# A change to a kernel

A Trainium2 kernel in raw Bass. Each change is traced through the code before it is run; then its result is given, and at the end why.

## The inputs

From the reference program:

~~~python
kernel_name = 'mk_cond_resid_d4_seqx_r4_582bd2'
~~~

The reference program's inputs, by name, type and shape:

~~~text
x: float32 [16, 256, 256]
condB_tauraws: float32 [16]
cond_256: float32 [16, 64]
condB_bn2: float32 [16]
cond_1024: float32 [16, 256]
itok_B_0_2: int32 [16]
fside_Bx8_0: float32 [16, 8]
condB_sharedgateprob: float32 [16]
itok_B_0_7: int32 [16]
L0_cond_tau_ctx: float32 []
L0_cond_Wg: float32 [256, 512]
L0_cond_bg: float32 [256]
L0_cond_Wn1: float32 [64, 256]
L0_cond_bn1: float32 [64]
L0_cond_Wsoma: float32 [256, 256]
L0_cond_bsoma: float32 [256]
L0_cond_Wtemp: float32 [256, 256]
L0_cond_btemp: float32 [256]
L0_cond_Wout: float32 [256, 256]
L0_cond_gamma: float32 [256]
L0_cond_beta: float32 [256]
L1_cond_W1: float32 [256, 64]
L1_cond_b1: float32 [64]
L1_cond_v: float32 [64]
L2_cond_Wg: float32 [8, 256, 1024]
L2_cond_Wu: float32 [8, 256, 1024]
L2_cond_Wd: float32 [8, 1024, 256]
L2_cond_Sg: float32 [256, 1024]
L2_cond_Su: float32 [256, 1024]
L2_cond_Sd: float32 [1024, 256]
L3_cond_W1: float32 [256, 1024]
L3_cond_b1: float32 [1024]
L3_cond_W2: float32 [1024, 192]
L3_cond_b2: float32 [192]
L3_cond_We: float32 [8, 1024, 64]
L3_cond_be: float32 [8, 64]
~~~

## The kernel

This version passes the check below. Parts that the changes do not touch are left out, as marked.

~~~python
from contextlib import ExitStack
import concourse.bass as bass
from concourse import mybir
P = 128
B, S, D = 16, 256, 256
T = B * S
DH = D // P
BB = 2
BT = BB * S
NBLK = T // BT
ND = 16
NE, F = 8, 1024
FC = F // P
PART, NSH = 64, 192
A = 64
GROUPS = [[0], [1], [2, 3], [4, 5], [6, 7]]
SLOT = [0, 1, 0, 1, 0, 1, 0, 1]
WSLOTS = 9
WROW = DH * P * 2 + D
NRAW = 3
HROW = DH * P + NSH
PIECES = 42
NACC = 4
NEG = -1e30
class Counter:
    def __init__(self, sem):
        self.sem, self.count = sem, 0
    def after(self, by):
        self.count += by
        return self, self.count
class Lane:
    def __init__(self, counter):
        self.work, self.passed, self.counter = [], {}, counter
    def wait(self, *marks):
        for mark in marks:
            if mark is None:
                continue
            counter, count = mark
            if self.passed.get(counter, 0) < count:
                self.passed[counter] = count
                self.work.append(lambda eng, s=counter.sem, c=count: eng.wait_ge(s, c))
    def do(self, build, counter=None, by=1, quiet=False):
        if quiet:
            self.work.append(lambda eng: build())
            return None
        counter = counter or self.counter
        self.work.append(lambda eng: build().then_inc(counter.sem, by))
        return counter.after(by)
    def last(self):
        return self.counter, self.counter.count
def residual_stack_kernel(nc, xT, chunks, head_chunks, sidew, vec128, w64, vec16, masks, ident, we_rows,
# ... lines 52 to 54 left out
    ALU, ACT = mybir.AluOpType, mybir.ActivationFunctionType
    AX = mybir.AxisListType.X
    ctx = ExitStack()
    with ctx:
        def sb(name, shape, dt=fp32):
            return ctx.enter_context(nc.sbuf_tensor(name, shape, dt))
        def counter(name):
            return Counter(ctx.enter_context(nc.semaphore(name)))
# ... lines 63 to 65 left out
        res_hi = [sb(f"res_hi{i}", [P, DH, BT], f32r) for i in range(2)]
        res_lo = [sb(f"res_lo{i}", [P, DH, BT], f32r) for i in range(2)]
        acc = [sb(f"acc{i}", [P, DH, BT]) for i in range(NACC)]
        hid = [sb(f"hid{i}", [P, BT]) for i in range(3)]
        hid_hi = [sb(f"hid_hi{i}", [P, BT], f32r) for i in range(2)]
        hid_lo = [sb(f"hid_lo{i}", [P, BT], f32r) for i in range(2)]
        we_in = [sb(f"we_in{i}", [P, FC * PART]) for i in range(2 * BB)]
        x_in = [sb(f"x_in{i}", [P, DH, BT]) for i in range(2)]
        ema = [sb(f"ema{s}", [P, DH, S]) for s in range(BB)]
        gated = [sb(f"gated{s}", [P, DH, S]) for s in range(BB)]
        temporal = [sb(f"temporal{s}", [P, DH, S]) for s in range(BB)]
        trace = [[sb(f"trace{s}_{i}", [P, DH, S]) for i in range(3)] for s in range(BB)]
        soma = [sb(f"soma{s}", [P, DH, S]) for s in range(BB)]
        small = [sb(f"small{s}", [A, S]) for s in range(BB)]
        mod_pair = [sb(f"mod_pair{s}", [48, S], f32r) for s in range(BB)]
        stat = [sb(f"stat{s}", [P, S]) for s in range(BB)]
# ... lines 82 to 87 left out
        NSPLIT = 10 * D + 2 * A
        side_hi = sb("side_hi", [P, NSPLIT], f32r)
        side_lo = sb("side_lo", [P, NSPLIT], f32r)
        def weight(at, halves, width):
            return [t[:, at:at + halves * width].rearrange("p (k e) -> p k e", k=halves) for t in (side_hi, side_lo)]
        wg, wtemp, wsoma, wout, wn1 = (weight(at, n, w) for at, n, w in (
            (0, 4, D), (4 * D, 2, D), (6 * D, 2, D), (8 * D, 2, D), (10 * D, 2, A)))
        wa1_t = sb("wa1", [P, DH, A])
# ... lines 96 to 100 left out
        c64 = sb("c64", [A, w64.shape[1]])
# ... lines 102 to 104 left out
        bn2_half = sb("bn2_half", [ND, 1])
        mask = sb("mask", [P, 3, 2, S], bf16)
        idn = sb("idn", [P, P])
        sel = sb("sel", [48, ND], f32r)
        mean_w = sb("mean_w", [P, P], f32r)
        row_sum = sb("row_sum", [P, DH])
        eps = sb("eps", [P, 1])
        bl = sb("bl", [P, DH, ND])
        bl_top = sb("bl_top", [P, DH])
        bl_sum = sb("bl_sum", [P, DH])
        tau = sb("tau", [P, ND + 1])
        alpha = sb("alpha", [P, ND + 1])
        typ_i = sb("typ_i", [P, B], i32)
# ... lines 118 to 120 left out
        jc = sb("jc", [P, 5])
        ge = sb("ge", [P, B, NE])
        sg = sb("sg", [P, 2, B])
        coef = sb("coef", [P, NE + 1, B])
        ex_i = sb("ex_i", [P, B], i32)
# ... lines 126 to 128 left out
        be_sb = sb("be_sb", [NE, P])
        bias_b = sb("bias_b", [P, B])
        row_id = sb("row_id", [P, 1])
        bank = [ctx.enter_context(nc.psum_tensor(f"bank{i}", [P, 512], fp32)) for i in range(6)]
        ps_gate, ps_up, ps_side = bank[0:2], bank[2:4], bank[4:6]
        ps_out = ctx.enter_context(nc.psum_tensor("ps_out", [P, DH, BT], fp32))
        pe, act, dve, pool, sp = (Lane(counter(f"{n}_side")) for n in ("pe", "act", "dve", "pool", "sp"))
        s_early, s_late, s_mask = counter("early_in"), counter("late_in"), counter("mask_in")
        s_raw = [counter(f"raw_in{i}") for i in range(NRAW)]
        s_x = [counter(f"x_in{i}") for i in range(2)]
        s_we = [counter(f"we_in{i}") for i in range(2 * BB)]
        s_y = [counter(f"y_out{i}") for i in range(NACC)]
        s_whi, s_wlo, s_rhi, s_rlo = counter("w_hi"), counter("w_lo"), counter("res_hi"), counter("res_lo")
        s_gu, s_act, s_hid = counter("gate_up"), counter("activated"), counter("hidden")
        s_hhi, s_hlo, s_down, s_acc = counter("hidden_hi"), counter("hidden_lo"), counter("down"), counter("acc")
        def f(t):
            return t.bitcast(fp32)
        V, TS, TT, STT = nc.vector, nc.vector.tensor_scalar, nc.vector.tensor_tensor, nc.vector.scalar_tensor_tensor
        activate = nc.scalar.activation
        def products(out, pairs, counter=None, start=True, stop=True, lone=True):
            for i, (l, r) in enumerate(pairs):
                last = i == len(pairs) - 1
                mark = pe.do(lambda l=l, r=r, first=i == 0, last=last: nc.tensor.matmul(
                    out, l, r, start=start and first, stop=stop and last, skip_group_check=not lone),
                    counter, quiet=not last)
            return mark
        def exact(pairs):
            out = []
            for wh, wl, xh, xl in pairs:
                out += [(wh, xl), (wl, xh), (wh, xh)]
            return out
        def v(build, *marks):
            dve.wait(*marks)
            return dve.do(build)
        def a(build, *marks):
            act.wait(*marks)
            return act.do(build)
        def split(hi, lo, src, *marks):
            h = a(lambda: activate(hi, src, ACT.Copy), *marks)
            return h, v(lambda: TT(lo, src, f(hi), ALU.subtract), h, *marks)
        x_blk = xT.rearrange("(h p) t -> p h t", p=P)
        y_blk = yT.rearrange("(h p) t -> p h t", p=P)
        x_mark = {}
        def load_x(b):
            x_mark[b] = sp.do(lambda: nc.sync.dma_start(x_in[b % 2][:], x_blk[:, :, b * BT:(b + 1) * BT]),
                              s_x[b % 2], 16)
        def load(dst, src, counter):
            return sp.do(lambda: nc.sync.dma_start(dst, src), counter, 16)
        stage = [(x_in[1], 0), (acc[1], 4 * D), (acc[2], 8 * D)]
        load_x(0)
        load(tau[:], taus.partition_broadcast(P), s_early)
        load(v128[:], vec128[:], s_early)
        load(c64[:], w64[:], s_early)
        load(bn2[:], vec16[:], s_early)
        load(idn[:], ident[:], s_early)
        load(bl[:], blendT[:], s_early)
        for t, at in stage:
            n = min(4 * D, NSPLIT - at)
            early = load(t[:].rearrange("p h t -> p (h t)")[:, 0:n], sidew[:, at:at + n], s_early)
        mask_raw = acc[3][:].rearrange("p h t -> p (h t)")
        load(wa1_t[:].rearrange("p k a -> p (k a)"), sidew[:, NSPLIT:NSPLIT + 2 * A], s_late)
        for dst, src in ((typ_i[:], types.partition_broadcast(P)), (jc[:], jcount[:]),
                         (ge[:], gates.partition_broadcast(P)), (sg[:, 0, :], shared_gate.partition_broadcast(P)),
                         (ex_i[:], experts.partition_broadcast(P)), (row_id[:], prow[:]), (be_sb[:], be_pad[:])):
            late = load(dst, src, s_late)
        mask_a = load(mask_raw, masks[:, 0:2].rearrange("p n j l -> p (n j l)"), s_mask)
        def setup_early():
            for lane in (dve, act):
                lane.wait(early)
            e = a(lambda: activate(alpha[:], tau[:], ACT.Exp))
            v(lambda: TS(half128[:, 0:2], bg, 0.5, None, ALU.mult))
            v(lambda: TS(half128[:, 2:4], btemp, 0.5, None, ALU.mult))
            v(lambda: TS(bn2_half[:], bn2[:], 0.5, None, ALU.mult))
            e = v(lambda: TS(alpha[:], alpha[:], 1.0, None, ALU.add), e)
            v(lambda: V.reciprocal(alpha[:], alpha[:]), e)
            w = acc[2][:].rearrange("p h t -> p (h t)")[:, 0:2 * D].rearrange("p (k e) -> p k e", k=2)
            t = v(lambda: V.tensor_reduce(row_sum[:], w, AX, ALU.add))
            t = v(lambda: TS(row_sum[:], row_sum[:], -1.0 / D, None, ALU.mult), t)
            for k in range(DH):
                centred = v(lambda k=k: TS(w[:, k, :], w[:, k, :], row_sum[:, k:k + 1], None, ALU.add), t)
            for t, at in stage:
                n = min(4 * D, NSPLIT - at)
                m = split(side_hi[:, at:at + n], side_lo[:, at:at + n],
                          t[:].rearrange("p h t -> p (h t)")[:, 0:n], centred if at == 8 * D else None)
            pe.wait(*m)
            t = v(lambda: V.memset(stat[0][:, 0:P], 1.0 / D))
            v(lambda: V.tensor_copy(mean_w[:], stat[0][:, 0:P]), t)
            for s in range(BB):
                v(lambda s=s: V.memset(f(mod_pair[s][:]), 0.0))
            v(lambda: V.memset(eps[:], 1e-5))
            t = v(lambda: V.memset(f(sel[:]), 0.0))
            v(lambda: V.tensor_copy(sel[0:ND, :], idn[0:ND, 0:ND]), t)
            done = v(lambda: V.tensor_copy(sel[32:32 + ND, :], idn[0:ND, 0:ND]), t)
            return m, done
        def setup_blend():
            t = v(lambda: V.tensor_reduce(bl_top[:], bl[:], AX, ALU.max))
            t = v(lambda: TS(bl_top[:], bl_top[:], -1.0, None, ALU.mult), t)
            for h in range(DH):
                t = a(lambda h=h: activate(bl[:, h, :], bl[:, h, :], ACT.Exp, bias=bl_top[:, h:h + 1],
                                           accum_out=bl_sum[:, h:h + 1]), t)
            t = v(lambda: V.reciprocal(bl_sum[:], bl_sum[:]), t)
            for h in range(DH):
                m = v(lambda h=h: TS(bl[:, h, :], bl[:, h, :], bl_sum[:, h:h + 1], 0.5, ALU.mult, ALU.mult), t)
            return m
        def setup_late():
            for lane in (dve, act, pe, pool):
                lane.wait(late, mask_a)
            v(lambda: V.tensor_copy(v_rep[:], v_col.broadcast_to([A, P])))
            v(lambda: V.tensor_copy(mask[:, 0:2].rearrange("p n j l -> p (n j l)"), mask_raw))
            v(lambda: V.memset(mask[:, 2], 0.0))
            eq = (lambda j: mask[:, 2, j, j * P:(j + 1) * P])
            t = None
            for j in range(2):
                t = v(lambda j=j: V.tensor_copy(eq(j), idn[:]), dve.last())
            t = v(lambda: V.tensor_copy(typ[:, 0, :], typ_i[:]))
            t0 = v(lambda: TS(typ[:, 1, :], typ[:, 0, :], 0.0, None, ALU.is_equal), t)
            t1 = v(lambda: TS(typ[:, 2, :], typ[:, 0, :], 1.0, None, ALU.is_equal), t)
            t = v(lambda: TT(typ[:, 4, :], typ[:, 1, :], typ[:, 2, :], ALU.add), t0, t1)
            t = v(lambda: TS(typ[:, 3, :], typ[:, 4, :], -1.0, 1.0, ALU.mult, ALU.add), t)
            v(lambda: TS(pen[:], typ[:, 1:4, :], NEG, None, ALU.mult), t)
            for j in range(2):
                u = v(lambda j=j: TS(cnt[:, :, j], typ[:, 1, :], jc[:, j:j + 1], None, ALU.mult), t)
                u = v(lambda j=j: STT(cnt[:, :, j], typ[:, 2, :], jc[:, 2 + j:3 + j], cnt[:, :, j],
                                      ALU.mult, ALU.add), u)
                v(lambda j=j: STT(cnt[:, :, j], typ[:, 3, :], jc[:, 4:5], cnt[:, :, j], ALU.mult, ALU.add), u)
            t = v(lambda: TS(sg[:, 1, :], sg[:, 0, :], -1.0, 1.0, ALU.mult, ALU.add))
            for e in range(NE):
                v(lambda e=e: TT(coef[:, e, :], ge[:, :, e], sg[:, 1, :], ALU.mult), t)
            v(lambda: V.tensor_copy(coef[:, NE, :], sg[:, 0, :]))
            t = v(lambda: V.tensor_copy(ex_f[:, 0, :], ex_i[:]))
            t2 = v(lambda: TS(ex_f[:, 1, :], ex_f[:, 0, :], float(P), row_id[:], ALU.mult, ALU.add), t)
            rows = v(lambda: V.tensor_copy(ex_row[:], ex_f[:, 1, :]), t2)
            t = v(lambda: TS(onehot[:], ex_f[0:NE, 0, :], row_id[0:NE, :], None, ALU.is_equal), t)
            pe.wait(t)
            t = products(ps_gate[0][:, 0:B], [(be_sb[:], onehot[:])])
            done = v(lambda: TS(bias_b[:], ps_gate[0][:, 0:B], b2b, None, ALU.add), t)
            return rows, done
        weights_split, early_done = setup_early()
        blend_done = setup_blend()
        pe.wait(early_done)
        act.wait(blend_done)
        late_marks = {}
        res_ready, acc_stored, side_done = {}, {}, [None, None]
        def layers01(b, s):
            q = b * BB + s
            tok = slice(s * S, (s + 1) * S)
            X = x_in[b % 2][:, :, tok]
            x1, cen, sm = temporal[s], ema[s], small[s]
            one, two = (one_hi[s], one_lo[s]), (two_hi[s], two_lo[s])
            ps = ps_side[s]
            both = ps[:].rearrange("p (h t) -> p h t", h=2)
            free = [None]
            for lane in (pe, act, dve, pool):
                lane.wait(side_done[s], x_mark[b])
            def project(w, pairs, *marks):
                pe.wait(free[0], *marks)
                for h in range(DH):
                    c = slice(h * P, (h + 1) * P)
                    m = products(both[:, h, :], exact(
                        [(w[0][:, k, c], w[1][:, k, c], xh, xl) for k, (xh, xl) in enumerate(pairs)]))
                return m
            def halves(pair):
                return [(pair[0][:, h, :], pair[1][:, h, :]) for h in range(DH)]
            def upper(pair, src, *marks):
                return a(lambda: activate(pair[0][:], src, ACT.Copy), *marks)
            def lower(pair, src, hi, *marks):
                return v(lambda: TT(pair[1][:], src, f(pair[0][:]), ALU.subtract), hi, *marks)
            x_hi = upper(one, X)
            for h in range(DH):
                ctx_done = v(lambda h=h: V.tensor_tensor_scan(
                    cen[:, h, :], alpha[:, ND:ND + 1].broadcast_to([P, S]), X[:, h, :], 0.0, ALU.mult, ALU.add),
                    early_done)
            yield
            x_lo = lower(one, X, x_hi)
            ctx_hi = upper(two, cen[:], ctx_done)
            yield
            ctx_lo = lower(two, cen[:], ctx_hi)
            pe.wait(x_hi, x_lo)
            m = products(ps[0:A, 0:S], exact([(wn1[0][:, k, :], wn1[1][:, k, :], *p)
                                              for k, p in enumerate(halves(one))]))
            h1 = free[0] = a(lambda: activate(sm[:], ps[0:A, 0:S], ACT.Gelu, bias=bn1), m)
            yield
            m = project(wsoma, halves(one))
            for h in range(DH):
                soma_done = free[0] = a(lambda h=h: activate(soma[s][:, h, :], both[:, h, :], ACT.Gelu,
                                                             bias=bsoma[:, h:h + 1]), m)
            yield
            mod = stat[s][0:ND, :]
            pe.wait(h1, free[0])
            m = products(ps[0:ND, 0:S], [(wn2, sm[:])])
            m = free[0] = a(lambda: activate(mod, ps[0:ND, 0:S], ACT.Tanh, bias=bn2_half[:], scale=0.5), m, early_done)
            yield
            g = project(wg, halves(one) + halves(two), ctx_hi, ctx_lo)
            for h in range(DH):
                g2 = free[0] = a(lambda h=h: activate(gated[s][:, h, :], both[:, h, :], ACT.Tanh,
                                                      bias=half128[:, h:h + 1], scale=0.5), g)
            m = v(lambda: TS(mod, mod, 0.5, 1.0, ALU.mult, ALU.add), m)
            mh = v(lambda: V.tensor_copy(mod_pair[s][0:ND, :], mod), m)
            m = v(lambda: TT(mod_pair[s][32:32 + ND, :], mod, f(mod_pair[s][0:ND, :]), ALU.subtract), mh)
            yield
            gated_done = v(lambda: STT(gated[s][:], gated[s][:], 1.0, X, ALU.add, ALU.mult), g2)
            scanned, weighed, added = {}, {}, {}
            for d in range(ND + 2):
                yield
                if d < ND:
                    tr = trace[s][d % 3]
                    pe.wait(free[0], m)
                    mb = products(ps[:, 0:S], [(sel[:, d:d + 1].broadcast_to([48, P]), mod_pair[s][:])])
                    t = free[0] = v(lambda tr=tr: TT(
                        tr[:], gated[s][:], ps[:, 0:S].unsqueeze(1).broadcast_to([P, DH, S]), ALU.mult),
                        mb, gated_done, added.get(d - 3))
                    for h in range(DH):
                        scanned[d] = v(lambda h=h, d=d, tr=tr: V.tensor_tensor_scan(
                            tr[:, h, :], alpha[:, d:d + 1].broadcast_to([P, S]), tr[:, h, :], 0.0,
                            ALU.mult, ALU.add), t)
                if 0 < d <= ND:
                    k = d - 1
                    tr = trace[s][k % 3]
                    dst = temporal[s] if k == 0 else tr
                    act.wait(scanned[k], blend_done)
                    for h in range(DH):
                        weighed[k] = act.do(lambda h=h, k=k, tr=tr, dst=dst: activate(
                            dst[:, h, :], tr[:, h, :], ACT.Copy, scale=bl[:, h, k:k + 1]))
                if d > 1:
                    k = d - 2
# ... lines 354 to 382 left out
            yield
            pe.wait(free[0], q_hi, q_lo)
            g = products(ps[:, 0:S], [(mean_w[:], half[:, h, :]) for half in reversed(one) for h in range(DH)])
            g = free[0] = a(lambda: activate(stat[s][:], ps[:, 0:S], ACT.Sqrt, bias=eps[:]), g)
            yield
            g = v(lambda: V.reciprocal(stat[s][:], stat[s][:]), g)
            g = v(lambda: TT(cen[:], cen[:], stat[s][:].unsqueeze(1).broadcast_to([P, DH, S]), ALU.mult), g, c_done)
            for h in range(DH):
                g2 = v(lambda h=h: TS(cen[:, h, :], cen[:, h, :], gamma[:, h:h + 1], beta[:, h:h + 1],
                                      ALU.mult, ALU.add), g)
            x1_done = v(lambda: TT(x1[:], cen[:], X, ALU.add), g2)
            yield
            pe.wait(x1_done, free[0])
            g = products(ps[0:A, 0:S], [(wa1_t[:, k, :], x1[:, k, :]) for k in range(DH)])
            g = free[0] = a(lambda: activate(sm[:], ps[0:A, 0:S], ACT.Tanh, bias=ba1), g)
            yield
            pe.wait(g)
            g = products(ps[:, 0:S], [(v_rep[:], sm[:])])
            score, prob = trace[s][0:2]
            t = free[0] = v(lambda: STT(score[:], mask[:, 0], pen[:, 0, q:q + 1],
                                        ps[:, 0:S].unsqueeze(1).broadcast_to([P, 2, S]), ALU.mult, ALU.add), g)
            for n in (1, 2):
                t = v(lambda n=n: STT(score[:], mask[:, n], pen[:, n, q:q + 1], score[:], ALU.mult, ALU.add), t)
            t = v(lambda: V.tensor_reduce(top[s][:], score[:], AX, ALU.max), t)
            t = v(lambda: TS(top[s][:], top[s][:], -1.0, None, ALU.mult), t)
            yield
            for j in range(2):
                t2 = a(lambda j=j: activate(prob[:, j, :], score[:, j, :], ACT.Exp, bias=top[s][:, j:j + 1],
                                            accum_out=den[s][:, j:j + 1]), t)
            pe.wait(free[0])
            for lh in range(2):
                for dh in range(DH):
# ... lines 415 to 423 left out
            yield
            pe.wait(t2, free[0])
            for j in range(2):
                for lh in range(2):
# ... lines 428 to 432 left out
            yield
            pe.wait(xt_hi, xt_lo, pt_hi, pt_lo)
            for dh in range(DH):
                c = slice(dh * P, (dh + 1) * P)
                pooled = products(both[:, dh, :], exact([(one[0][:, lh, c], one[1][:, lh, c],
                                                          two[0][:, lh, :], two[1][:, lh, :]) for lh in range(2)]))
            t = v(lambda: TT(acc[b % NACC][:, :, tok], both, x1[:], ALU.add), pooled,
                  acc_stored[b - NACC] if b >= NACC else None)
            side_done[s] = t
            res_ready.setdefault(b, []).append(t)
            yield
        def layers01_block(b):
            if b + 1 < NBLK:
                sp.wait(side_done[0], side_done[1], *weights_split)
                load_x(b + 1)
            yield from zip(*[layers01(b, s) for s in range(BB)])
        plan = []
        for blocks in GROUPS:
            plan += [("expert", e, c) for e in range(NE + 1) for c in range(FC)]
            plan += [("head", b, c) for b in blocks for c in range(FC)]
        raw_in, raw_free, w_ready, w_free = {}, [None] * NRAW, {}, {}
        fetched, cut = [0], [0]
        we_here, we_free = {}, [None] * (2 * BB)
        def fetch():
            n = fetched[0]
            if n >= len(plan):
                return
            fetched[0] += 1
            kind, e, c = plan[n]
            sp.wait(raw_free[n % NRAW])
            dst, src = ((w_raw[n % NRAW][:], chunks[e, c]) if kind == "expert"
                        else (w_raw[n % NRAW][:, 0:HROW], head_chunks[c]))
            raw_in[n] = sp.do(lambda: nc.sync.dma_start(dst, src), s_raw[n % NRAW], 16)
        def gather(b):
            for s in range(BB):
                i, q = SLOT[b] * BB + s, b * BB + s
                pool.wait(late_marks["rows"], we_free[i])
                we_here[q] = pool.do(lambda q=q, i=i: nc.gpsimd.indirect_dma_start(
                    out=we_in[i][:], out_offset=None, in_=we_rows[:],
                    in_offset=bass.IndirectOffsetOnAxis(ap=ex_row[:, q:q + 1], axis=0)), s_we[i], 16)
        def cut_next():
            n = cut[0]
            cut[0] += 1
            k, raw = n % WSLOTS, w_raw[n % NRAW]
            kind, e, c = plan[n]
            arrived = [raw_in[n]]
            if kind == "expert":
                parts = [(slice(0, WROW), raw[:])]
            else:
                rest = raw[:, HROW - PART:HROW]
                routed = [we_in[SLOT[e] * BB + s][:, c * PART:(c + 1) * PART] for s in range(BB)]
                parts = [(slice(0, HROW), raw[:, 0:HROW]), (slice(HROW, HROW + PART), routed[0]),
                         (slice(HROW + PART, HROW + 2 * PART), rest),
                         (slice(HROW + 2 * PART, HROW + 3 * PART), routed[1])]
                arrived += [we_here[e * BB + s] for s in range(BB)]
            act.wait(w_free.get(n - WSLOTS), *arrived)
            for at, src in parts:
                hi = act.do(lambda at=at, src=src: activate(w_hi[k][:, at], src, ACT.Copy), s_whi)
            dve.wait(hi, w_free.get(n - WSLOTS), *arrived)
            for at, src in parts:
                lo = dve.do(lambda at=at, src=src: TT(w_lo[k][:, at], src, f(w_hi[k][:, at]), ALU.subtract), s_wlo)
            raw_free[n % NRAW] = lo
            if kind == "head" and c == FC - 1:
                for s in range(BB):
                    we_free[SLOT[e] * BB + s] = lo
                if e + 2 < NBLK:
                    gather(e + 2)
            w_ready[n] = (hi, lo)
            fetch()
# ... lines 502 to 506 left out
        def split_residual(b, slot, marks):
            act.wait(slot_free[slot], *marks)
            hi = act.do(lambda: activate(res_hi[slot][:], acc[b % NACC][:], ACT.Copy), s_rhi)
            dve.wait(hi, slot_free[slot], *marks)
            lo = dve.do(lambda: TT(res_lo[slot][:], acc[b % NACC][:], f(res_hi[slot][:]), ALU.subtract), s_rlo)
            slot_marks[slot] = (hi, lo)
        class Step:
            def __init__(self, b, slot, c, n, last):
                self.b, self.slot, self.c, self.n, self.last = b, slot, c, n, last
                self.k = n % WSLOTS
                self.i = step_no[0]
                step_no[0] += 1
            def front_products(self, out, at):
                k, slot = self.k, self.slot
                cols = [slice(at + h * P, at + (h + 1) * P) for h in range(DH)]
                return products(out[:], exact([(w_hi[k][:, cols[h]], w_lo[k][:, cols[h]],
                                                res_hi[slot][:, h, :], res_lo[slot][:, h, :]) for h in range(DH)]), s_gu)
            def late(self):
                i, j = self.i % 2, self.i % 3
                act.wait(self.hid, hl_free[i])
                self.hi = act.do(lambda: activate(hid_hi[i][:], hid[j][:], ACT.Copy), s_hhi)
                pool.wait(self.hi, self.hid, hl_free[i])
                self.lo = pool.do(lambda: nc.gpsimd.tensor_tensor(hid_lo[i][:], hid[j][:], f(hid_hi[i][:]),
                                                                  ALU.subtract), s_hlo)
                hid_free[j] = self.lo
            def back_products(self, out, weight, tok=slice(0, BT), clears=True, lone=True):
                i = self.i % 2
                return products(out, exact([(weight[0], weight[1], hid_hi[i][:, tok], hid_lo[i][:, tok])]), s_down,
                                start=self.c == 0 and clears, stop=self.c == FC - 1, lone=lone)
            def back(self):
                pe.wait(self.hi, self.lo)
                if self.c == 0:
                    pe.wait(out_free[0])
                m = self.down()
                hl_free[self.i % 2] = m
                if self.last:
                    w_free[self.n] = m
                if self.c == FC - 1:
                    dve.wait(m, acc_done.get(self.b))
                    out_free[0] = acc_done[self.b] = self.close()
        class ExpertStep(Step):
            def __init__(self, e, *args):
                super().__init__(*args)
                self.e = e
            def front(self):
                i = self.i % 2
                pe.wait(*w_ready[self.n], *slot_marks[self.slot], *gu_free[i])
                self.gate = self.front_products(ps_gate[i], 0)
                self.up = self.front_products(ps_up[i], DH * P)
                slot_free[self.slot] = self.up
            def mid(self):
                i, j = self.i % 2, self.i % 3
                act.wait(self.gate, hid_free[j])
                m = act.do(lambda: activate(hid[j][:], ps_gate[i][:], ACT.Silu), s_act)
                dve.wait(m, self.up)
                self.hid = dve.do(lambda: TT(hid[j][:], hid[j][:], ps_up[i][:], ALU.mult), s_hid)
                gu_free[i] = [m, self.hid]
            def down(self):
                for h in range(DH):
                    c = slice(2 * DH * P + h * P, 2 * DH * P + (h + 1) * P)
                    m = self.back_products(ps_out[:, h, :], (w_hi[self.k][:, c], w_lo[self.k][:, c]))
                return m
            def close(self):
                X = acc[self.b % NACC]
                dve.wait(*slot_marks[self.slot])
                for s in range(BB):
                    q, tok = self.b * BB + s, slice(s * S, (s + 1) * S)
                    r = dve.do(lambda q=q, tok=tok: STT(X[:, :, tok], ps_out[:, :, tok], coef[:, self.e, q:q + 1],
                                                        X[:, :, tok], ALU.mult, ALU.add), s_acc)
                return r
        class HeadStep(Step):
            def front(self):
                i = self.i % 2
                pe.wait(*w_ready[self.n], *slot_marks[self.slot], *gu_free[i])
                self.pre = self.front_products(ps_gate[i], 0)
                slot_free[self.slot] = self.pre
            def mid(self):
                i, j = self.i % 2, self.i % 3
                act.wait(self.pre, hid_free[j])
                self.hid = act.do(lambda: activate(hid[j][:], ps_gate[i][:], ACT.Gelu,
                                                   bias=b1h[:, self.c:self.c + 1]), s_act)
                gu_free[i][0] = self.hid
# ... lines 589 to 596 left out
            def close(self):
                b = self.b
                X = acc[b % NACC]
                dve.wait(*slot_marks[self.slot])
                r = dve.do(lambda: STT(X[:, 0, :], ps_out[:, 0, :], b2a, X[:, 0, :], ALU.add, ALU.add), s_acc)
                for s in range(BB):
                    q, tok = b * BB + s, slice(s * S, (s + 1) * S)
                    r = dve.do(lambda q=q, tok=tok: STT(X[:, 1, tok], ps_out[:, 1, tok], bias_b[:, q:q + 1],
                                                        X[:, 1, tok], ALU.add, ALU.add), s_acc)
                sp.wait(r)
                acc_stored[b] = sp.do(lambda: nc.sync.dma_start(y_blk[:, :, b * BT:(b + 1) * BT], X[:]),
                                      s_y[b % NACC], 16)
                return r
        for _ in range(NRAW):
            fetch()
        for i, _ in enumerate(layers01_block(0)):
            if i == 12:
                late_marks["rows"], late_marks["done"] = setup_late()
        for lane in (pe, act, dve, pool):
            lane.wait(late_marks["done"])
        queue = []
        occupant = [None, None]
        final = {}
        side_work = (p for b in range(1, NBLK) for p in layers01_block(b))
        side = {"rate": 0.0, "due": 0.0}
        def some_side_work():
            side["due"] += side["rate"]
            if side["due"] >= 1.0:
                side["due"] -= 1.0
                next(side_work, None)
        to_split = [(b, kind) for blocks in GROUPS for kind in ("x2", "x3") for b in blocks]
        def split_ready(force=False):
            while to_split:
                b, kind = to_split[0]
                slot = SLOT[b]
                if kind == "x2":
                    if occupant[slot] is not None or len(res_ready.get(b, ())) < BB:
                        return
                    occupant[slot] = b
                    split_residual(b, slot, res_ready[b])
                else:
                    if b not in final or (step_no[0] < final[b] + 2 and not force):
                        return
                    split_residual(b, slot, [acc_done[b]])
                split_kinds.add(to_split.pop(0))
        split_kinds = set()
        def run(step, kind):
            split_ready()
            if (step.b, kind) not in split_kinds:
                finish()
                split_ready(force=True)
            step.front()
            step.mid()
            if kind == "x3" and step.c == FC - 1:
                occupant[step.slot] = None
            queue.append(step)
            if len(queue) > 1:
                queue[-2].late()
            if len(queue) > 2:
                back()
            while cut[0] < len(plan) and cut[0] - WSLOTS in w_free:
                cut_next()
            some_side_work()
        def back():
            step = queue.pop(0)
            step.back()
            if isinstance(step, ExpertStep) and step.e == NE and step.c == FC - 1:
                final[step.b] = step_no[0]
        def finish():
            if queue:
                queue[-1].late()
            while queue:
                back()
        def most(g):
            best, steps = 0.0, 0
            for k in range(g, len(GROUPS) - 1):
                steps += (NE + 2) * FC * len(GROUPS[k])
                best = max(best, (PIECES * GROUPS[k + 1][-1] - made[0]) / (steps - 4 * (k - g + 1)))
            return min(1.0, best)
        made = [0]
        def counted(work):
            for p in work:
                made[0] += 1
                yield p
        side_work = counted(side_work)
        gather(0)
        gather(1)
        split_ready()
        for _ in range(WSLOTS):
            cut_next()
        n0 = 0
        for g, blocks in enumerate(GROUPS):
            side["rate"] = most(g)
            for e in range(NE + 1):
                for i, b in enumerate(blocks):
                    for c in range(FC):
                        run(ExpertStep(e, b, SLOT[b], c, n0 + e * FC + c, b == blocks[-1]), "x2")
            for i, b in enumerate(blocks):
                for c in range(FC):
                    run(HeadStep(b, SLOT[b], c, n0 + (NE + 1 + i) * FC + c, True), "x3")
            n0 += (NE + 1 + len(blocks)) * FC
            while g + 1 < len(GROUPS) and len(res_ready.get(GROUPS[g + 1][-1], ())) < BB:
                next(side_work)
        finish()
        for b in range(NBLK):
            sp.wait(acc_stored[b])
        block = ctx.enter_context(nc.Block())
        @block.sync
        def _(eng):
            for w in sp.work:
                w(eng)
        @block.tensor
        def _(eng):
            for w in pe.work:
                w(eng)
        @block.vector
        def _(eng):
            for w in dve.work:
                w(eng)
        @block.scalar
        def _(eng):
            for w in act.work:
                w(eng)
        @block.gpsimd
        def _(eng):
            for w in pool.work:
                w(eng)
def kernel(**inputs):
# ... lines 725 to 728 left out
    def rows(w):
        k = w.shape[0] // P
        return np.ascontiguousarray(w.reshape(k, P, -1).transpose(1, 0, 2)).reshape(P, -1)
    def cols(v):
        return v.reshape(-1, P).T
    def chunk_rows(gate, up, down):
        first = [w.reshape(DH, P, FC, P).transpose(2, 1, 0, 3).reshape(FC, P, DH * P) for w in (gate, up)]
        return np.concatenate(first + [down.reshape(FC, P, D)], axis=2)
# ... lines 737 to 744 left out
    masks = np.stack([key > j[:, :, None], key < j[:, :, None]], 1).astype(f32)
    jcount = np.concatenate([j + 1, S - j, np.full((P, 1), S - 1)], 1).astype(f32)
    be_pad = np.zeros((NE, P), f32)
# ... lines 748 to 778 left out
    for name, arr in arrays.items():
        arr = np.ascontiguousarray(arr)
        maps[f"in_{name}"] = arr
        args.append(nc.dram_tensor(f"in_{name}", arr.shape, mybir.dt.from_np(arr.dtype), kind="ExternalInput").ap())
    args.append(nc.dram_tensor("out_yT", (D, T), mybir.dt.float32, kind="ExternalOutput").ap())
# ... lines 784 to 787 left out
~~~

## The check

Each version is built for the chip and then run in the instruction-level simulator with its race detector on. The run must end, and the outputs must be finite and agree with the reference within bounds. A version can fail by a data race, a semaphore race, a deadlock, NaN or inf, wrong values, a read of memory that it has not written, or a refusal by the build. The simulator fills memory that was never written with NaN and refuses most reads of bytes that still belong to an earlier tile. The race detector takes semaphore waits and drains, with what follows from them, as order. Queue order serves between TensorE's matmuls and transposes, except in the row-tile case below; on another engine it does not order a compute instruction's write after an earlier compute instruction's read, whatever the distance. It also counts as data races, when nothing orders them, two engines on one PSUM bank and 32-partition quadrant, reads included; two matmuls from different row tiles of one tiling mode into one bank and quadrant; and two Pool instructions in which different Q7 cores both read or both write the same 16 partitions, the cores being counted from each operand's start partition. A wait on an engine's compute instruction covers its earlier compute instructions. Most reads of SBUF or PSUM bytes last written under another tensor's name are refused, padding included.

## Change 1, to the kernel above

~~~diff
--- before.py
+++ after.py
@@ -19,7 +19,8 @@
 WROW = DH * P * 2 + D
 NRAW = 3
 HROW = DH * P + NSH
-PIECES = 42
+BEHIND = 20
+PIECES = 44
 NACC = 4
 NEG = -1e30
 class Counter:
@@ -70,7 +71,7 @@
         hid_hi = [sb(f"hid_hi{i}", [P, BT], f32r) for i in range(2)]
         hid_lo = [sb(f"hid_lo{i}", [P, BT], f32r) for i in range(2)]
         we_in = [sb(f"we_in{i}", [P, FC * PART]) for i in range(2 * BB)]
-        x_in = [sb(f"x_in{i}", [P, DH, BT]) for i in range(2)]
+        x_in = [[sb(f"x_in{s}_{i}", [P, DH, S]) for i in range(2)] for s in range(BB)]
         ema = [sb(f"ema{s}", [P, DH, S]) for s in range(BB)]
         gated = [sb(f"gated{s}", [P, DH, S]) for s in range(BB)]
         temporal = [sb(f"temporal{s}", [P, DH, S]) for s in range(BB)]
@@ -133,9 +134,10 @@
         ps_gate, ps_up, ps_side = bank[0:2], bank[2:4], bank[4:6]
         ps_out = ctx.enter_context(nc.psum_tensor("ps_out", [P, DH, BT], fp32))
         pe, act, dve, pool, sp = (Lane(counter(f"{n}_side")) for n in ("pe", "act", "dve", "pool", "sp"))
-        s_early, s_late, s_mask = counter("early_in"), counter("late_in"), counter("mask_in")
+        s_tau, s_early, s_late = counter("tau_in"), counter("early_in"), counter("late_in")
+        s_side = [counter(f"side_in{i}") for i in range(3)]
         s_raw = [counter(f"raw_in{i}") for i in range(NRAW)]
-        s_x = [counter(f"x_in{i}") for i in range(2)]
+        s_x = [[counter(f"x_in{s}_{i}") for i in range(2)] for s in range(BB)]
         s_we = [counter(f"we_in{i}") for i in range(2 * BB)]
         s_y = [counter(f"y_out{i}") for i in range(NACC)]
         s_whi, s_wlo, s_rhi, s_rlo = counter("w_hi"), counter("w_lo"), counter("res_hi"), counter("res_lo")
@@ -169,57 +171,55 @@
         x_blk = xT.rearrange("(h p) t -> p h t", p=P)
         y_blk = yT.rearrange("(h p) t -> p h t", p=P)
         x_mark = {}
-        def load_x(b):
-            x_mark[b] = sp.do(lambda: nc.sync.dma_start(x_in[b % 2][:], x_blk[:, :, b * BT:(b + 1) * BT]),
-                              s_x[b % 2], 16)
+        def load_x(b, s):
+            at = (b * BB + s) * S
+            x_mark[b, s] = sp.do(lambda: nc.sync.dma_start(x_in[s][b % 2][:], x_blk[:, :, at:at + S]),
+                                 s_x[s][b % 2], 16)
         def load(dst, src, counter):
             return sp.do(lambda: nc.sync.dma_start(dst, src), counter, 16)
-        stage = [(x_in[1], 0), (acc[1], 4 * D), (acc[2], 8 * D)]
-        load_x(0)
-        load(tau[:], taus.partition_broadcast(P), s_early)
+        stage = [(acc[0], 0), (acc[1], 4 * D), (acc[2], 8 * D)]
+        stage = [(t[:].rearrange("p h t -> p (h t)")[:, 0:min(4 * D, NSPLIT - at)], at) for t, at in stage]
+        load_x(0, 0)
+        taus_in = load(tau[:], taus.partition_broadcast(P), s_tau)
+        load_x(0, 1)
+        side_in = {at: load(t, sidew[:, at:at + t.shape[1]], s_side[n]) for n, (t, at) in
+                   reversed(list(enumerate(stage)))}
+        load(c64[:], w64[:], s_early)
         load(v128[:], vec128[:], s_early)
-        load(c64[:], w64[:], s_early)
         load(bn2[:], vec16[:], s_early)
         load(idn[:], ident[:], s_early)
-        load(bl[:], blendT[:], s_early)
-        for t, at in stage:
-            n = min(4 * D, NSPLIT - at)
-            early = load(t[:].rearrange("p h t -> p (h t)")[:, 0:n], sidew[:, at:at + n], s_early)
+        early = load(bl[:], blendT[:], s_early)
         mask_raw = acc[3][:].rearrange("p h t -> p (h t)")
-        load(wa1_t[:].rearrange("p k a -> p (k a)"), sidew[:, NSPLIT:NSPLIT + 2 * A], s_late)
-        for dst, src in ((typ_i[:], types.partition_broadcast(P)), (jc[:], jcount[:]),
-                         (ge[:], gates.partition_broadcast(P)), (sg[:, 0, :], shared_gate.partition_broadcast(P)),
-                         (ex_i[:], experts.partition_broadcast(P)), (row_id[:], prow[:]), (be_sb[:], be_pad[:])):
-            late = load(dst, src, s_late)
-        mask_a = load(mask_raw, masks[:, 0:2].rearrange("p n j l -> p (n j l)"), s_mask)
+        late_loads = [(wa1_t[:].rearrange("p k a -> p (k a)"), sidew[:, NSPLIT:NSPLIT + 2 * A]),
+                      (typ_i[:], types.partition_broadcast(P)), (jc[:], jcount[:]),
+                      (ge[:], gates.partition_broadcast(P)), (sg[:, 0, :], shared_gate.partition_broadcast(P)),
+                      (ex_i[:], experts.partition_broadcast(P)), (row_id[:], prow[:]), (be_sb[:], be_pad[:]),
+                      (mask_raw, masks.rearrange("p n j l -> p (n j l)"))]
         def setup_early():
-            for lane in (dve, act):
-                lane.wait(early)
-            e = a(lambda: activate(alpha[:], tau[:], ACT.Exp))
+            e = a(lambda: activate(alpha[:], tau[:], ACT.Exp), taus_in)
+            for s in range(BB):
+                v(lambda s=s: V.memset(f(mod_pair[s][:]), 0.0))
+            v(lambda: V.memset(eps[:], 1e-5))
+            t2 = v(lambda: V.memset(stat[0][:, 0:P], 1.0 / D))
+            t = v(lambda: V.memset(f(sel[:]), 0.0))
+            e = v(lambda: TS(alpha[:], alpha[:], 1.0, None, ALU.add), e)
+            alpha_done = v(lambda: V.reciprocal(alpha[:], alpha[:]), e)
+            yield alpha_done
+            v(lambda: V.tensor_copy(mean_w[:], stat[0][:, 0:P]), t2)
+            w = stage[2][0][:, 0:2 * D].rearrange("p (k e) -> p k e", k=2)
+            t2 = v(lambda: V.tensor_reduce(row_sum[:], w, AX, ALU.add), side_in[8 * D])
+            t2 = v(lambda: TS(row_sum[:], row_sum[:], -1.0 / D, None, ALU.mult), t2)
+            for k in range(DH):
+                centred = v(lambda k=k: TS(w[:, k, :], w[:, k, :], row_sum[:, k:k + 1], None, ALU.add), t2)
+            for src, at in reversed(stage):
+                yield split(side_hi[:, at:at + src.shape[1]], side_lo[:, at:at + src.shape[1]], src,
+                            side_in[at], centred if at == 8 * D else None)
+            dve.wait(early)
             v(lambda: TS(half128[:, 0:2], bg, 0.5, None, ALU.mult))
             v(lambda: TS(half128[:, 2:4], btemp, 0.5, None, ALU.mult))
             v(lambda: TS(bn2_half[:], bn2[:], 0.5, None, ALU.mult))
-            e = v(lambda: TS(alpha[:], alpha[:], 1.0, None, ALU.add), e)
-            v(lambda: V.reciprocal(alpha[:], alpha[:]), e)
-            w = acc[2][:].rearrange("p h t -> p (h t)")[:, 0:2 * D].rearrange("p (k e) -> p k e", k=2)
-            t = v(lambda: V.tensor_reduce(row_sum[:], w, AX, ALU.add))
-            t = v(lambda: TS(row_sum[:], row_sum[:], -1.0 / D, None, ALU.mult), t)
-            for k in range(DH):
-                centred = v(lambda k=k: TS(w[:, k, :], w[:, k, :], row_sum[:, k:k + 1], None, ALU.add), t)
-            for t, at in stage:
-                n = min(4 * D, NSPLIT - at)
-                m = split(side_hi[:, at:at + n], side_lo[:, at:at + n],
-                          t[:].rearrange("p h t -> p (h t)")[:, 0:n], centred if at == 8 * D else None)
-            pe.wait(*m)
-            t = v(lambda: V.memset(stat[0][:, 0:P], 1.0 / D))
-            v(lambda: V.tensor_copy(mean_w[:], stat[0][:, 0:P]), t)
-            for s in range(BB):
-                v(lambda s=s: V.memset(f(mod_pair[s][:]), 0.0))
-            v(lambda: V.memset(eps[:], 1e-5))
-            t = v(lambda: V.memset(f(sel[:]), 0.0))
             v(lambda: V.tensor_copy(sel[0:ND, :], idn[0:ND, 0:ND]), t)
-            done = v(lambda: V.tensor_copy(sel[32:32 + ND, :], idn[0:ND, 0:ND]), t)
-            return m, done
+            yield v(lambda: V.tensor_copy(sel[32:32 + ND, :], idn[0:ND, 0:ND]), t)
         def setup_blend():
             t = v(lambda: V.tensor_reduce(bl_top[:], bl[:], AX, ALU.max))
             t = v(lambda: TS(bl_top[:], bl_top[:], -1.0, None, ALU.mult), t)
@@ -231,8 +231,10 @@
                 m = v(lambda h=h: TS(bl[:, h, :], bl[:, h, :], bl_sum[:, h:h + 1], 0.5, ALU.mult, ALU.mult), t)
             return m
         def setup_late():
+            for dst, src in late_loads:
+                late = load(dst, src, s_late)
             for lane in (dve, act, pe, pool):
-                lane.wait(late, mask_a)
+                lane.wait(late)
             v(lambda: V.tensor_copy(v_rep[:], v_col.broadcast_to([A, P])))
             v(lambda: V.tensor_copy(mask[:, 0:2].rearrange("p n j l -> p (n j l)"), mask_raw))
             v(lambda: V.memset(mask[:, 2], 0.0))
@@ -263,23 +265,25 @@
             t = products(ps_gate[0][:, 0:B], [(be_sb[:], onehot[:])])
             done = v(lambda: TS(bias_b[:], ps_gate[0][:, 0:B], b2b, None, ALU.add), t)
             return rows, done
-        weights_split, early_done = setup_early()
-        blend_done = setup_blend()
-        pe.wait(early_done)
-        act.wait(blend_done)
+        setting_up = setup_early()
+        alpha_done = next(setting_up)
+        ready = {}
         late_marks = {}
         res_ready, acc_stored, side_done = {}, {}, [None, None]
         def layers01(b, s):
             q = b * BB + s
             tok = slice(s * S, (s + 1) * S)
-            X = x_in[b % 2][:, :, tok]
+            X = x_in[s][b % 2][:]
             x1, cen, sm = temporal[s], ema[s], small[s]
             one, two = (one_hi[s], one_lo[s]), (two_hi[s], two_lo[s])
             ps = ps_side[s]
             both = ps[:].rearrange("p (h t) -> p h t", h=2)
             free = [None]
             for lane in (pe, act, dve, pool):
-                lane.wait(side_done[s], x_mark[b])
+                lane.wait(side_done[s], x_mark[b, s])
+            if b + 1 < NBLK:
+                sp.wait(side_done[s])
+                load_x(b + 1, s)
             def project(w, pairs, *marks):
                 pe.wait(free[0], *marks)
                 for h in range(DH):
@@ -297,28 +301,29 @@
             for h in range(DH):
                 ctx_done = v(lambda h=h: V.tensor_tensor_scan(
                     cen[:, h, :], alpha[:, ND:ND + 1].broadcast_to([P, S]), X[:, h, :], 0.0, ALU.mult, ALU.add),
-                    early_done)
+                    alpha_done)
             yield
             x_lo = lower(one, X, x_hi)
             ctx_hi = upper(two, cen[:], ctx_done)
             yield
             ctx_lo = lower(two, cen[:], ctx_hi)
-            pe.wait(x_hi, x_lo)
+            pe.wait(x_hi, x_lo, *ready["side_8"])
+            act.wait(early)
             m = products(ps[0:A, 0:S], exact([(wn1[0][:, k, :], wn1[1][:, k, :], *p)
                                               for k, p in enumerate(halves(one))]))
             h1 = free[0] = a(lambda: activate(sm[:], ps[0:A, 0:S], ACT.Gelu, bias=bn1), m)
             yield
-            m = project(wsoma, halves(one))
+            m = project(wsoma, halves(one), *ready["side_4"])
             for h in range(DH):
                 soma_done = free[0] = a(lambda h=h: activate(soma[s][:, h, :], both[:, h, :], ACT.Gelu,
                                                              bias=bsoma[:, h:h + 1]), m)
             yield
             mod = stat[s][0:ND, :]
-            pe.wait(h1, free[0])
+            pe.wait(h1, free[0], early)
             m = products(ps[0:ND, 0:S], [(wn2, sm[:])])
-            m = free[0] = a(lambda: activate(mod, ps[0:ND, 0:S], ACT.Tanh, bias=bn2_half[:], scale=0.5), m, early_done)
-            yield
-            g = project(wg, halves(one) + halves(two), ctx_hi, ctx_lo)
+            m = free[0] = a(lambda: activate(mod, ps[0:ND, 0:S], ACT.Tanh, bias=bn2_half[:], scale=0.5), m, ready["small"])
+            yield
+            g = project(wg, halves(one) + halves(two), ctx_hi, ctx_lo, *ready["side_0"])
             for h in range(DH):
                 g2 = free[0] = a(lambda h=h: activate(gated[s][:, h, :], both[:, h, :], ACT.Tanh,
                                                       bias=half128[:, h:h + 1], scale=0.5), g)
@@ -332,7 +337,7 @@
                 yield
                 if d < ND:
                     tr = trace[s][d % 3]
-                    pe.wait(free[0], m)
+                    pe.wait(free[0], m, ready["small"])
                     mb = products(ps[:, 0:S], [(sel[:, d:d + 1].broadcast_to([48, P]), mod_pair[s][:])])
                     t = free[0] = v(lambda tr=tr: TT(
                         tr[:], gated[s][:], ps[:, 0:S].unsqueeze(1).broadcast_to([P, DH, S]), ALU.mult),
@@ -345,7 +350,7 @@
                     k = d - 1
                     tr = trace[s][k % 3]
                     dst = temporal[s] if k == 0 else tr
-                    act.wait(scanned[k], blend_done)
+                    act.wait(scanned[k], ready["blend"])
                     for h in range(DH):
                         weighed[k] = act.do(lambda h=h, k=k, tr=tr, dst=dst: activate(
                             dst[:, h, :], tr[:, h, :], ACT.Copy, scale=bl[:, h, k:k + 1]))
@@ -387,6 +392,7 @@
             yield
             g = v(lambda: V.reciprocal(stat[s][:], stat[s][:]), g)
             g = v(lambda: TT(cen[:], cen[:], stat[s][:].unsqueeze(1).broadcast_to([P, DH, S]), ALU.mult), g, c_done)
+            yield
             for h in range(DH):
                 g2 = v(lambda h=h: TS(cen[:, h, :], cen[:, h, :], gamma[:, h:h + 1], beta[:, h:h + 1],
                                       ALU.mult, ALU.add), g)
@@ -403,6 +409,7 @@
                                         ps[:, 0:S].unsqueeze(1).broadcast_to([P, 2, S]), ALU.mult, ALU.add), g)
             for n in (1, 2):
                 t = v(lambda n=n: STT(score[:], mask[:, n], pen[:, n, q:q + 1], score[:], ALU.mult, ALU.add), t)
+            yield
             t = v(lambda: V.tensor_reduce(top[s][:], score[:], AX, ALU.max), t)
             t = v(lambda: TS(top[s][:], top[s][:], -1.0, None, ALU.mult), t)
             yield
@@ -441,11 +448,6 @@
             side_done[s] = t
             res_ready.setdefault(b, []).append(t)
             yield
-        def layers01_block(b):
-            if b + 1 < NBLK:
-                sp.wait(side_done[0], side_done[1], *weights_split)
-                load_x(b + 1)
-            yield from zip(*[layers01(b, s) for s in range(BB)])
         plan = []
         for blocks in GROUPS:
             plan += [("expert", e, c) for e in range(NE + 1) for c in range(FC)]
@@ -609,21 +611,43 @@
                 return r
         for _ in range(NRAW):
             fetch()
-        for i, _ in enumerate(layers01_block(0)):
-            if i == 12:
+        for i, _ in enumerate(zip(*[layers01(0, s) for s in range(BB)])):
+            if i == 0:
+                ready["side_8"] = next(setting_up)
+                ready["side_4"] = next(setting_up)
+            elif i == 1:
+                ready["side_0"] = next(setting_up)
+            elif i == 2:
+                ready["small"] = next(setting_up)
+            elif i == 5:
+                ready["blend"] = setup_blend()
+            elif i == 27:
                 late_marks["rows"], late_marks["done"] = setup_late()
+            elif i > 27 and cut[0] < WSLOTS:
+                cut_next()
+            elif cut[0] == WSLOTS and not we_here:
+                gather(0)
+                gather(1)
         for lane in (pe, act, dve, pool):
             lane.wait(late_marks["done"])
         queue = []
         occupant = [None, None]
         final = {}
-        side_work = (p for b in range(1, NBLK) for p in layers01_block(b))
+        def later_blocks(s):
+            for b in range(1, NBLK):
+                yield from layers01(b, s)
+        first, second = later_blocks(0), later_blocks(1)
         side = {"rate": 0.0, "due": 0.0}
+        def side_piece():
+            made[0] += 1
+            next(first, None)
+            if made[0] > BEHIND:
+                next(second, None)
         def some_side_work():
             side["due"] += side["rate"]
             if side["due"] >= 1.0:
                 side["due"] -= 1.0
-                next(side_work, None)
+                side_piece()
         to_split = [(b, kind) for blocks in GROUPS for kind in ("x2", "x3") for b in blocks]
         def split_ready(force=False):
             while to_split:
@@ -670,20 +694,11 @@
         def most(g):
             best, steps = 0.0, 0
             for k in range(g, len(GROUPS) - 1):
-                steps += (NE + 2) * FC * len(GROUPS[k])
-                best = max(best, (PIECES * GROUPS[k + 1][-1] - made[0]) / (steps - 4 * (k - g + 1)))
+                steps += (NE + 1 + (len(GROUPS[k]) == 1)) * FC * len(GROUPS[k])
+                best = max(best, (PIECES * GROUPS[k + 1][-1] + BEHIND - made[0]) / (steps - 4 * (k - g + 1)))
             return min(1.0, best)
         made = [0]
-        def counted(work):
-            for p in work:
-                made[0] += 1
-                yield p
-        side_work = counted(side_work)
-        gather(0)
-        gather(1)
         split_ready()
-        for _ in range(WSLOTS):
-            cut_next()
         n0 = 0
         for g, blocks in enumerate(GROUPS):
             side["rate"] = most(g)
@@ -691,12 +706,14 @@
                 for i, b in enumerate(blocks):
                     for c in range(FC):
                         run(ExpertStep(e, b, SLOT[b], c, n0 + e * FC + c, b == blocks[-1]), "x2")
+            if len(blocks) > 1:
+                side["rate"] = 0.0
             for i, b in enumerate(blocks):
                 for c in range(FC):
                     run(HeadStep(b, SLOT[b], c, n0 + (NE + 1 + i) * FC + c, True), "x3")
             n0 += (NE + 1 + len(blocks)) * FC
             while g + 1 < len(GROUPS) and len(res_ready.get(GROUPS[g + 1][-1], ())) < BB:
-                next(side_work)
+                side_piece()
         finish()
         for b in range(NBLK):
             sp.wait(acc_stored[b])
~~~

### Trace

1. Hunks in order.
- Constants: BEHIND = 20, PIECES 42 to 44.
- `x_in` becomes [s][i] tiles [P, DH, S].
- Semaphores: `s_tau`, `s_side[0..2]`, `s_x[s][i]`; `s_mask` goes.
- Loads: `load_x(b, s)`; stage 0 moves from `x_in[1]` to `acc[0]`; the late loads become a list issued in `setup_late`.
- `setup_early` becomes a generator with five yields.
- `layers01` takes waits from `ready[...]`, issues its own next x load and gains two yields.
- `layers01_block` goes.
- The block 0 loop places setup, `cut_next` and `gather`.
- Side work runs as two streams, `first` ahead of `second` by 20 pieces; rates change.

2. Space and shapes. Old x_in: 2 x 2 x 512 x 4 = 8192 bytes per partition; new: 4 x 2 x 256 x 4 = 8192. NSPLIT = 2560 + 128 = 2688, so stage widths are 1024, 1024, 640, each inside a 1024-column acc. `w` takes columns 0:512 of the third. The host stacks two masks, so `masks` is [P, 2, 2, 256] = 1024 columns, which fits `acc[3]`.

3. Semaphores. `s_early` takes five loads and `early` = 80, the full total. `s_late` takes nine, and `late` = 144. `s_tau` and each `s_side[n]` see one load, 16. The Trainium skill's DMA page says partial counts show nothing about which bytes landed, and warns about two DMAs in flight on one semaphore; every wait here is on a full total. For `s_x[s][0]`, load 2 follows `sp.wait(side_done[s])` from block 0, which itself needed load 0. No count is ambiguous.

4. Is an x tile overwritten while read? In block b, `load_x(b + 1, s)` writes `x_in[s][(b+1)%2]`, used in block b-1. Its readers are ACT `upper(one, X)`, the DVE `lower` (waits on x_hi), scans, gated and x1. `side_done[s]` is a later DVE mark, so it covers the DVE readers and, through x_hi, ACT. At b=0 the target `x_in[s][1]` is fresh, because stage no longer lives there. Block 1 waits on `x_mark[1, s]`.

5. Stage in `acc[0]`. It is read by the ACT and DVE split of side_0, and written by the last TT of block 0. DVE order alone would not cover that write. However `project(wg, ..., *ready["side_0"])` makes PE wait on both split marks, and the chain PE, ACT tanh, DVE, onward to `pooled` reaches the write. `acc[1]` and `acc[2]` are first written in blocks 1 and 2, later on the same chain.

6. Setup values, piece by piece. Piece 0 uses alpha: the scans wait on `alpha_done`, and Exp waits on `taus_in`. After yield 0, side_8 and side_4 are ready; after 1, side_0; after 2, small; after 5, blend.
- Piece 2 reads wn1 (columns from 10D, in side_8) and bn1, after `pe.wait(..., *ready["side_8"])` and `act.wait(early)`.
- Piece 3 reads wsoma (6D to 8D, side_4).
- Piece 4 reads wn2 after `early` on PE, and bn2_half after `ready["small"]`.
- Piece 5 reads wg after side_0, and half128 on ACT, which already passed small, a later DVE mark.
- wtemp sits in side_4 and wout in side_8, both waited on.
Each key exists before its use.

7. `stat[0]` is the memset source of `mean_w`, and ACT writes `mod` over it in piece 4. The copy precedes the small mark on DVE, and that ACT instruction waits on small. The `mod_pair` memsets precede small too, so the DVE copy waiting on `m` is ordered after them. `sel` goes to PE through `pe.wait(free[0], m, ready["small"])`. The in-place centring waits on t2 after the reduce, and ACT waits on `centred`. All closed.

8. Is `bl` ready when first used? `setup_blend` runs after yield 5; its DVE reduce follows `dve.wait(early)`, and ACT has passed early in piece 2. The d=1 body comes after yield 7 and waits on `ready["blend"]`.

9. Is `setup_late` too late at i == 27? Yields 0 to 5 lie before the loop, and the loop's 18 make 6 to 23. Lines 354 to 382 are partly left out; let them hold u yields. Then come A (24+u), B (25+u), the new one (26+u) and the one after x1_done (27+u). The wa1 products run only after that, so even u = 0 puts the late loads first in program order. `v_rep` is written on DVE before `onehot`; `pe.wait(t)` on onehot covers it before PE reads it. mask and pen are also before onehot, and the score STT waits on g, which descends from PE work after that wait.

10. `cut_next` in the loop: i = 28..36 cuts nine slots, and i = 37 gathers. With 44 pieces per block the last i is 43, so both happen. `cut_next` waits on `raw_in`, fetched earlier, and the first nine entries are expert chunks. `gather` waits on `late_marks["rows"]`, the DVE copy into `ex_row`. The bias product in bank 0 is read by DVE under `done`, which PE waits on before the first step.

11. Does the leading stream ask for `acc_stored[b - NACC]` before it exists? Run the rates.
- Group 0: k=0 gives 64/76, k=1 gives 152/152 = 1.0, k=2 240/292. Rate 1.0, made = 80.
- Group 1: 72/76 = 0.947, 80 steps, made about 155.
- Group 2: k=2 gives 85/140 = 0.607, k=3 173/280 = 0.618; 144 steps give made about 244, then rate 0 for heads.
- Group 3: 84/140 = 0.6, made about 330.
Block 4 of `first` ends at made 176, in group 2, after store 0. Block 5 ends at 220, well into group 2, after store 1, closed two steps into it. Block 6 ends at 264, about 33 steps into group 3, after store 2. Block 7 ends at 308, after store 3. Every key exists.

12. `second` trails by 20: made 64 completes block 1, 152 block 3, 240 block 5, 328 block 7. The `while` loop supplies any missing pieces, and `next(first, None)` tolerates the end. Do the unaligned streams share tiles? Visible tiles, `ps_side[s]`, `free` and `side_done[s]` are per s; acc halves are disjoint by `tok`, each waiting on the store. `res_ready` holds both marks before the split.

13. Deadlock. Every wait names a mark made earlier in program order, and each lane keeps that order, so no cycle can form. The sp wait on `side_done[s]` also points backwards. The removed `weights_split` wait protected only stage data in `x_in[1]`, now elsewhere. The removed `pe.wait(early_done)` and `act.wait(blend_done)` are replaced as in steps 6 and 8.

14. The two added yields split DVE chains whose next instruction still waits on its own mark (`g`, `t`). Nothing is lost.

15. Weighing. The riskiest accesses are the reuse of `acc[0]` for stage data, closed by `*ready["side_0"]` in the wg projection, and the lead of `first` over the stores, closed by the counts in step 11. Left-out lines 354 to 382 cannot be checked for old names. No fault follows from the printed lines, so a pass is forecast.

Verdict before the run: it passes the check (chance of passing: 87 in 100).

### Result

The version passed the check.

## Why change 1 passed

A near version failed with a semaphore race:

~~~text
SemaphoreRace: SP (I-66) increments semaphore 114:x_in0 from 16 to 32 and is not ordered after Pool (I-30797)'s wait for it >= 16, which can be met by SP (I-52) (incremented it to 16) and also by this update: on hardware the wait may pass after either.
~~~

From that version to this one:

~~~diff
--- before.py
+++ after.py
@@ -138,5 +138,5 @@
         s_side = [counter(f"side_in{i}") for i in range(3)]
         s_raw = [counter(f"raw_in{i}") for i in range(NRAW)]
-        s_x = [counter(f"x_in{s}") for s in range(BB)]
+        s_x = [[counter(f"x_in{s}_{i}") for i in range(2)] for s in range(BB)]
         s_we = [counter(f"we_in{i}") for i in range(2 * BB)]
         s_y = [counter(f"y_out{i}") for i in range(NACC)]
@@ -174,5 +174,6 @@
         def load_x(b, s):
             at = (b * BB + s) * S
-            x_mark[b, s] = sp.do(lambda: nc.sync.dma_start(x_in[s][b % 2][:], x_blk[:, :, at:at + S]), s_x[s], 16)
+            x_mark[b, s] = sp.do(lambda: nc.sync.dma_start(x_in[s][b % 2][:], x_blk[:, :, at:at + S]),
+                                 s_x[s][b % 2], 16)
         def load(dst, src, counter):
             return sp.do(lambda: nc.sync.dma_start(dst, src), counter, 16)
@@ -633,5 +634,8 @@
         occupant = [None, None]
         final = {}
-        first, second = ((p for b in range(1, NBLK) for p in layers01(b, s)) for s in range(BB))
+        def later_blocks(s):
+            for b in range(1, NBLK):
+                yield from layers01(b, s)
+        first, second = later_blocks(0), later_blocks(1)
         side = {"rate": 0.0, "due": 0.0}
         def side_piece():
~~~

The easiest place to break is the early x load. `layers01(0, s)` issues `load_x(1, s)` at once, because `sp.wait(side_done[s])` adds nothing while `side_done[s]` is None. Meanwhile all four compute lanes, Pool included, wait for `x_mark[0, s]` at count 16.

The near version used one `s_x[s]` for both loads. Its message shows the effect: SP I-66, which is `load_x(1, 0)`, takes `x_in0` from 16 to 32, and nothing orders it after Pool I-30797's wait for 16 or after the increments of SP I-52, load 0, which that wait counted. Either load's increments can then meet that wait. The message states this for the wait for 16, and the Trainium skill's DMA page agrees: two DMAs in flight on one semaphore can fill the count before the first has landed, so where a wait counts only the first, the page advises one semaphore per in-flight slot.

The repair also replaces the nested generator expressions behind `first, second`. Their inner `layers01(b, s)` reads `s` only when it runs, after the unpacking has left it at 1, so both streams would have run `s = 1`. `later_blocks(s)` binds `s` for each stream. The message does not report that fault, and both instructions behind the reported race, the load and the wait, come from block 0.

Here `s_x[s][b % 2]` gives the two loads separate counters. The first reuse of `s_x[s][0]` is load 2, issued in block 1 after `sp.wait(side_done[s])` has a real block 0 mark. That mark covers the ACT and DVE waits through printed lines. Pool's own wait need not lie before it: the mark follows DVE's wait for load 0, so load 2's increments come after the ones that Pool's wait counted. The clean run supports it for the simulator only.

The staged weights in `acc[0]` are kept safe by `*ready["side_0"]` before the `wg` products.

On a chip. No chip run of this version is shown, and a pass in the simulator leaves that open.

The trace in hindsight. The forecast was right. Step 3 decided it: each wait is on a full total, and load 2 on `s_x[s][0]` follows block 0's mark. It did not consider Pool, the very lane in the near version's message, and it did not note that loads 0 and 1 are in flight together, which is why the parity index is needed. The recount confirms 80 and 144 for the setup totals and the rates and made counts of step 11. Steps 9 and 13 touch left-out lines; step 9 bounds them with u, while step 13 says every wait names an earlier mark though some waits are not printed. The clean run settles those doubts in the simulator.

To carry over. When a prefetch is moved earlier so that two loads can be in flight and a wait counts only the first, check that each has its own semaphore, and that when a semaphore is reused the new load is ordered, for every lane that waited on its last count, including one that only waits, after that wait or after the increments that it counted.
